# A change to a kernel

A Trainium2 kernel in raw Bass. Each change is traced through the code before it is run; then its result is given, and at the end why.

## The kernel

This version passes the check below. Parts that the changes do not touch are left out, as marked.

~~~python
from contextlib import ExitStack
import concourse.bass as bass
from concourse import mybir
P = 128
ALU = mybir.AluOpType
# ... lines 6 to 18 stand in the diff
    H1, H2 = w1.shape[1], w2.shape[1]
    M1, M2 = H1 // P, H2 // P
    PAIRS = N * (N - 1) // 2
    R = 2 * P
    ROUNDS = B // R
    assert D == P and B % (2 * R) == 0 and w1.shape[0] == 2 * D + PAIRS and N == VECTORS
    PASSES = ROUNDS // 2
    Q = 4
    UNITS = 2
    QS = P // (UNITS * Q)
    COLS = 15
    JG = -(-COLS // Q)
    count = [min(JG, COLS - g * JG) for g in range(Q)]
# ... lines 32 to 38 stand in the diff
    SLOT = 64
    assert QS * SLOT == 2 * 512 and PAIR <= SLOT
    NR = N - len(SPREAD)
    groups = [list(range(a, min(a + 4, NR))) for a in range(0, NR, 4)]
    NG = len(groups)
    X = len(SPREAD)
    V = tables[SPREAD[0] - 1].shape[0]
    KP = 125
    KH = 4
# ... lines 48 to 59 stand in the diff
        def ps(name, shape):
            return ctx.enter_context(nc.psum_tensor(name, shape, F32))
# ... lines 62 to 102 stand in the diff
        def split_count(n):
            return PIECES.index(n) + 1
        def piece(n, hi):
            if n < X:
                return (t_hi if hi else t_lo)[0:KP, T0[n]:T0[n + 1]].rearrange("p t d -> p (t d)")
            a, b = W_PIECES[n - X]
# ... lines 109 to 135 stand in the diff
        pads_zero = sem("pads_zero")
        dense_w_in = sem("dense_w_in")
        mlp_w_in = sem("mlp_w_in")
        dense_w_sum = sem("dense_w_sum")
        x_hi_made = sem("x_hi_made")
        x_lo_made = sem("x_lo_made")
        idx_in = [sem(f"idx_in{v}") for v in range(4)]
        dense_in = [sem(f"dense_in{u}") for u in range(2)]
        gathered = [[sem(f"gathered{u}_{k}") for k in range(NG)] for u in range(2)]
        tiles_begun = sem("tiles_begun")
        weights_left = sem("weights_left")
        pauses_begun = sem("pauses_begun")
        pauses_made = sem("pauses_made")
# ... lines 149 to 155 stand in the diff
        dots_done = sem("dots_done")
        inter_by_act = sem("inter_by_act")
        inter_by_dve = sem("inter_by_dve")
        quadrants_begun = sem("quadrants_begun")
        h1_done = sem("h1_done")
        relu1_done = sem("relu1_done")
        h2_done = sem("h2_done")
# ... lines 163 to 169 stand in the diff
            return isinstance(i, int)
        def items_made(i, r, k=0):
# ... lines 172 to 181 stand in the diff
                step((i, 1), (i, 0))
                step((i + 1, 0), (i, 1))
            last_step(PASSES - 1)
        block = ctx.enter_context(nc.Block())
        @block.sync
        def _(sp):
            def load_idx(i, v):
                sp.dma_start(idx[v][:], ids[bass.ds(i * (4 * P) + v * P, P), :]).then_inc(idx_in[v], 16)
            def load_dense(i, v):
                u = v % 2
                sp.dma_start(rows[u][:, 0, :], dense[bass.ds(i * (4 * P) + v * P, P), :]).then_inc(dense_in[u], 16)
            def load_table(n):
# ... lines 194 to 201 stand in the diff
                    load_dense(0, n)
                    load_idx(0, n + 1)
            load_idx(0, 3)
# ... lines 205 to 232 stand in the diff
            def pause(i, v, n):
                if static(i) and i == 0 and v == 0 and n == 0:
                    pool.wait_ge(ident_made, 1)
                else:
                    pool.wait_ge(pauses_made, i * (4 * PAUSES) + v * PAUSES + n)
                pool.sem_inc(pauses_begun, 1)
                pool.memset(unread, 0.0).then_inc(pauses_made, 1)
            def gather_tile(i, v, first):
                pool.wait_ge(idx_in[v], i * 16 + 16)
                pool.wait_ge(transposed, i * (4 * NG) + groups_of(v - 1))
                pool.sem_inc(tiles_begun, 1)
                for k, group in enumerate(groups):
                    for s in group:
                        if s == NR - 8 and first and v == 1:
                            pool.wait_ge(lo_made, split_count(DENSE_W))
                            pool.sem_inc(weights_left, 1)
                        if ORDER[s]:
# ... lines 250 to 262 stand in the diff
            pool.memset(ident[:], 1.0).then_inc(ident_set, 1)
            pool.wait_ge(ident_set, 1)
            pool.affine_select(out=ident[:], in_=ident[:], compare_op=ALU.is_equal, fill=0.0, base=0,
                               pattern=[[-1, P]], channel_multiplier=1).then_inc(ident_made, 1)
            for v in range(4):
                gather_tile(0, v, True)
            with pool.Fori(0, PASSES - 1) as i:
# ... lines 270 to 272 left out
        def _(pe):
            def transpose_rows(i, v, ks):
                u = v % 2
                for k in ks:
                    group = groups[k]
                    kk = v * NG + k
                    n_gathers = len([s for s in group if ORDER[s]])
                    pe.wait_ge(gathered[u][k], i * (32 * n_gathers) + (v // 2 + 1) * 16 * n_gathers)
                    if k == 0:
                        pe.wait_ge(dense_in[u], i * 32 + (v // 2 + 1) * 16)
                    freed = vecs_by_dve if kk % 2 else vecs_by_act
                    pe.wait_ge(freed, i * (2 * NG) + kk // 2 + 1)
# ... lines 285 to 291 stand in the diff
                    end = (v + 1) * NG
                    pe.wait_ge(vecs_by_act, i * (2 * NG) + (end + 1) // 2 + 1)
                    pe.wait_ge(vecs_by_dve, i * (2 * NG) + end // 2 + 1)
                    if v % 2 == 0:
                        pe.wait_ge(fetched, items_made(i, v // 2))
# ... lines 297 to 345 stand in the diff
                        pe.wait_ge(relu1_done, i * (2 * M1) + r * M1 + m - 1)
                    for at in range(3 * (JG + 1)):
                        if at < 2 * (JG + 1):
                            jj, w, x = at // 2, (w_hi, w_lo)[at % 2], x_hi
# ... lines 350 to 356 stand in the diff
            def layer2(i, r, m):
                if m == 0:
                    pe.wait_ge(mlp_w_in, 64)
                    pe.wait_ge(relu1_done, i * (2 * M1) + (r + 1) * M1)
                for k in range(M1):
                    last = pe.matmul(mlp_ps[m], w2_sb[:, k, m * P:(m + 1) * P], h1_sb[:, k, :],
                                     start=(k == 0), stop=(k == M1 - 1))
                last.then_inc(h2_done, 1)
            def layer3(i, r):
                pe.wait_ge(relu2_done, i * (2 * M2) + (r + 1) * M2)
                for k in range(M2):
                    last = pe.matmul(mlp_ps[0][0:1], w3_sb[:, k:k + 1], h2_sb[:, k, :],
# ... lines 369 to 423 stand in the diff
                transpose_rows(i, 2, range(NG))
                layer1(i, 0, 0)
                dots(i, 2, 0)
                layer1(i, 0, 1, 2)
                dots(i, 2, 1)
                transpose_rows(i, 3, (0, 1))
                layer1(i, 0, 3)
                transpose_rows(i, 3, (2,))
                layer2(i, 0, 0)
                layer2(i, 0, 1)
                transpose_rows(i, 3, (3, 4))
                dots(i, 3, 0)
                layer3(i, 0)
                dots(i, 3, 1)
                layer1(i, 1, *range(M1))
                layer2(i, 1, 0)
                layer2(i, 1, 1)
                layer3(i, 1)
            passes(pe, step, last_step)
        def copy_vecs(eng, copy, i, v, k, done):
            kk = v * NG + k
            a, n = groups[k][0], len(groups[k])
            eng.wait_ge(transposed, i * (4 * NG) + groups_of(0) + kk + 1)
            copy(vecs[v // 2][:, v % 2, :, a:a + n],
                 vec_ps[kk % 2][:, 0:n * P].rearrange("p (f b) -> p b f", f=n)).then_inc(done, 1)
        def products_of(q, a, n):
            o = q % 2 * N
            return dots_ps[q * 32:q * 32 + N, :, o + a:o + a + n].rearrange("p s j -> p j s")
        def inter_of(u, q, g, a, n):
            return inter[g * 32:g * 32 + N, a:a + n, u * (Q * QS) + q * QS:u * (Q * QS) + (q + 1) * QS]
        def in_turn(x):
# ... lines 455 to 467 stand in the diff
                if n == DENSE_W:
                    act.wait_ge(dense_w_sum, 1)
                nc.scalar.copy(piece(n, True), staged_piece(n)).then_inc(hi_made, 1)
            def take_vectors(i, v, *ks):
                for k in ks:
# ... lines 473 to 492 stand in the diff
                        act.wait_ge(mlp_w_in, 64)
                    act.wait_ge(h1_done, i * (2 * M1) + r * M1 + m + 1)
                    nc.scalar.activation(h1_sb[:, m, :], mlp_ps[m % 2], ACT.Relu,
                                         bias=b1_sb[:, m:m + 1]).then_inc(relu1_done, 1)
            def rectify2(i, r, *ms):
                for m in ms:
                    act.wait_ge(h2_done, i * (2 * M2) + r * M2 + M2)
                    nc.scalar.activation(h2_sb[:, m, :], mlp_ps[m], ACT.Relu,
                                         bias=b2_sb[:, m:m + 1]).then_inc(relu2_done, 1)
            def step(now, prev):
                i, r = now
# ... lines 504 to 552 stand in the diff
                take_products(i, 2, 0)
                rectify1(i, 0, 1, 2)
                take_products(i, 2, 1)
                take_vectors(i, 3, 1)
                rectify1(i, 0, 3)
                split_input(i, 2)
                rectify2(i, 0, 0, 1)
                take_vectors(i, 3, 3)
                take_products(i, 3, 0)
                take_products(i, 3, 1)
                split_input(i, 3)
                rectify1(i, 1, *range(M1))
                rectify2(i, 1, 0, 1)
# ... lines 566 to 598 stand in the diff
                dve.tensor_tensor(piece(n, False), staged_piece(n), piece(n, True).bitcast(F32),
                                  ALU.subtract).then_inc(lo_made, 1)
            def make_mask():
                dve.wait_ge(mask_begun, 1)
                dve.tensor_copy(mask_f, mask_i).then_inc(mask_steps, 1)
                dve.wait_ge(mask_steps, 1)
                for g in range(Q):
                    mine = slice(g * 32, (g + 1) * 32)
                    dve.tensor_scalar(mask_f[mine], mask_f[mine], -float(g * (32 + JG) + SECOND // 2), None,
                                      ALU.add).then_inc(mask_steps, 1)
                dve.wait_ge(mask_steps, Q + 1)
                dve.tensor_tensor(mask_f, mask_f, mask_f, ALU.mult).then_inc(mask_steps, 1)
                dve.wait_ge(mask_steps, Q + 2)
                dve.tensor_scalar(mask[:], mask_f, 40.0, None, ALU.is_gt).then_inc(mask_steps, 1)
                dve.wait_ge(mask_steps, Q + 3)
                dve.memset(inter[:], 0.0).then_inc(pads_zero, 1)
                dve.memset(vecs[0][:, :, :, N:], 0.0).then_inc(pads_zero, 1)
            def sum_dense_weights():
                dve.wait_ge(dense_w_in, 16)
                dve.wait_ge(staged[DENSE_W], 16)
                dense_part = staged_piece(DENSE_W)
                dve.tensor_tensor(dense_part, dense_part, w_dense2, ALU.add).then_inc(dense_w_sum, 1)
            def take_vectors(i, v, *ks):
                for k in ks:
                    assert (v * NG + k) % 2 == 1
# ... lines 624 to 630 stand in the diff
                        dve.copy_predicated(
                            inter_of(u, q, g, a, n),
# ... lines 633 to 691 stand in the diff
                take_vectors(i, 2, 1, 3)
                merge_products(i, 2, 0)
                merge_products(i, 2, 1)
                take_vectors(i, 3, 0, 2)
                split_input(i, 2)
                take_vectors(i, 3, 4)
                merge_products(i, 3, 0)
                keep_y(i, 0)
                merge_products(i, 3, 1)
                split_input(i, 3)
                keep_y(i, 1)
            passes(dve, step, last_step)
TABLES = [f"tbl_{f}" for f in range(26)]
INPUTS = ["r_dense_features", "ids", *TABLES, "W_top1", "b_top1", "W_top2", "b_top2", "W_top3"]
def columns_of_pairs():
    pairs = {}
    for c in range(15):
        for i in range(VECTORS):
            if 0 < (i - c) % VECTORS <= 13:
                pairs[i, c] = c
            elif 1 <= c <= 12 and i != c + 14:
                pairs[i, c] = c + 14
    assert len({frozenset(p) for p in ((i, j) for (i, _), j in pairs.items())}) == len(pairs) == 351
    return pairs
def lay_out_w1(w1):
    import numpy as np
    n, d = VECTORS, 128
    laid = np.zeros((128, 5, w1.shape[1]), w1.dtype)
    for (i, c), j in columns_of_pairs().items():
        g, jj = divmod(c, 4)
        a, b = sorted((ORDER[i], ORDER[j]))
        laid[32 * g + i, jj] = w1[d + a * n - a * (a + 1) // 2 + b - a - 1]
    laid[:, 4] = w1[:d]
    return laid.reshape(128, -1)
def kernel(**inputs):
    import numpy as np
    import concourse.bacc as bacc
    from concourse.bass_utils import run_bass_kernel_spmd
# ... lines 730 to 743 stand in the diff
~~~

## The check

Each version is built for the chip and then run in the instruction-level simulator with its race detector on. The run must end, and the outputs must be finite and agree with the reference within bounds. A version can fail by a data race, a semaphore race, a deadlock, NaN or inf, wrong values, a read of memory that it has not written, or a refusal by the build. The simulator fills memory that was never written with NaN and refuses most reads of bytes that still belong to an earlier tile.

## Change 1, to the kernel above

~~~diff
--- before.py
+++ after.py
@@ -6,13 +6,12 @@
 ACT = mybir.ActivationFunctionType
 F32 = mybir.dt.float32
 I32 = mybir.dt.int32
-F16 = mybir.dt.float16
 U32 = mybir.dt.uint32
 F32R = mybir.dt.float32r
 VECTORS = 27
-SPREAD = (1, 5, 6, 9, 14, 18, 24, 26, 2)
+SPREAD = (1, 5, 6, 9, 14, 18, 24, 26, 2, 8)
 ORDER = [f for f in range(VECTORS) if f not in SPREAD] + list(SPREAD)
-def dlrm_tower(nc, dense, ids, ids_spread_rows, tables, w1, w1_laid, b1, w2, b2, w3, out):
+def dlrm_tower(nc, dense, ids, ids_by_item, tables, w1, w1_laid, b1, w2, b2, w3, out):
     B, D = dense.shape
     F = len(tables)
     N = F + 1
@@ -32,7 +31,7 @@
     SECOND = 14
     merged = [(max(1, g * JG), min(12, g * JG + JG - 1) - max(1, g * JG) + 1) for g in range(Q)]
     PER_UNIT = Q * Q
-    NA, ND = UNITS * PER_UNIT + 1, UNITS * PER_UNIT
+    NA = ND = UNITS * PER_UNIT
     U = UNITS * 2
     NP = 32
     PAIR = 2 * N
@@ -48,12 +47,13 @@
     KT = [tables[f - 1].shape[0] // KP for f in SPREAD]
     T0 = [sum(KT[:n]) for n in range(X + 1)]
     LONG, SHORT = max(KT), min(KT)
-    assert all(tables[f - 1].shape[0] == KP * KT[n] and KT[n] in (LONG, SHORT) for n, f in enumerate(SPREAD))
-    assert KP * LONG <= 2048
-    halves = [-(-kt // KH) for kt in KT]
-    H0 = [sum(halves[:n]) for n in range(X + 1)]
+    assert all(tables[f - 1].shape[0] == KP * KT[n] for n, f in enumerate(SPREAD))
+    PARTS = [{8: ((0, 4), (4, 4)), 10: ((0, 3), (3, 3), (6, 2), (8, 2))}[kt] for kt in KT]
+    H0 = [sum(len(p) for p in PARTS[:n]) for n in range(X + 1)]
     H = H0[X]
-    assert X == 9 and NG == 5 and halves == [2] * 8 + [3]
+    RING = 3
+    NB = 2
+    assert X == 10 and NG == 5 and H % RING == 0 and X % NB == 0
     with ExitStack() as ctx:
         def sb(name, shape, dt=F32):
             return ctx.enter_context(nc.sbuf_tensor(name, shape, dt))
@@ -62,41 +62,37 @@
         def sem(name):
             return ctx.enter_context(nc.semaphore(name))
         ident = sb("ident", [P, P])
-        idx = [sb(f"idx{v}", [P, F], I32) for v in range(4)]
+        idx_sb = sb("idx_sb", [P, 4, NR - 1], I32)
+        idx = [idx_sb[:, v] for v in range(4)]
         rows = [sb(f"rows{u}", [P, NR, D]) for u in range(2)]
         vecs = [sb(f"vecs{s}", [P, 2, P, NP]) for s in range(2)]
-        inter = sb("inter", [P, JG + 1, P])
+        inter = sb("inter", [P, JG, P])
         x_hi = sb("x_hi", [P, JG + 1, R], F32R)
         x_lo = sb("x_lo", [P, JG + 1, R], F32R)
         w_hi = sb("w_hi", [P, JG + 1, H1], F32R)
         w_lo = sb("w_lo", [P, JG + 1, H1], F32R)
         w2_sb = sb("w2_sb", [P, M1, H2])
-        w3_sb = sb("w3_sb", [P, M2])
-        b1_sb = sb("b1_sb", [P, M1])
-        b2_sb = sb("b2_sb", [P, M2])
+        small = sb("small", [P, M1 + 2 * M2])
+        b1_sb, b2_sb, w3_sb = small[:, 0:M1], small[:, M1:M1 + M2], small[:, M1 + M2:]
         h1_sb = sb("h1_sb", [P, M1, R])
         h2_sb = h1_sb[:, 0:M2, :]
         w_dense1 = rows[1][:, NR - 8:NR - 4, :].rearrange("p s d -> p (s d)")
         w_dense2 = rows[1][:, NR - 4:NR, :].rearrange("p s d -> p (s d)")
         assert H1 == 4 * D
-        ids_wide = sb("ids_wide", [P, 2 * B], F16)
-        ids_i = ids_wide[32:32 + X].bitcast(I32)
-        y_sb = ids_wide[32:33].bitcast(F32)
-        ids_t = ids_wide[0:X, 0:B + R]
-        pick = ids_wide[0:X, B + R:B + R + X * P].rearrange("p (k q) -> p k q", q=P)
-        unread = ids_wide[64:P, 0:8 * P].bitcast(F32)
-        pick_f = vecs[0][:].rearrange("p t b n -> p (t b n)")[0:X, 0:X * P].rearrange("p (k q) -> p k q", q=P)
+        ids_sb = sb("ids_sb", [P, NB, R], I32)
+        y_wide = sb("y_wide", [P, 2 * R])
+        y_sb = y_wide[0:1].rearrange("p (r n) -> p r n", r=2)
+        unread = y_wide[64:P]
         row_of_i = [inter[:, n, 0:kt].bitcast(I32) for n, kt in enumerate((LONG, SHORT))]
         mask_i = inter[:, 2, 0:JG].bitcast(I32)
         mask_f = inter[:, 3, 0:JG]
-        row_of = {kt: sb(f"row_of{kt}", [P, kt]) for kt in (LONG, SHORT)}
         t_hi = sb("t_hi", [P, T0[X], D], F32R)
         t_lo = sb("t_lo", [P, T0[X], D], F32R)
         mask = sb("mask", [P, JG], I32)
-        onehot = [[sb(f"onehot{b}_{h}", [P, KH, R], F32R) for h in range(2)] for b in range(2)]
+        onehot = [sb(f"onehot{n}", [P, KH, R], F32R) for n in range(RING)]
         W_PIECES = ((0, 2), (4, 5), (2, 4))
         FIRST_W, DENSE_W, LAST_W = range(X, X + 3)
-        PIECES = [0, 1, 2, 3, 4, 5, DENSE_W, 6, 7, 8, FIRST_W, LAST_W]
+        PIECES = [0, 1, 2, 3, 4, 5, DENSE_W, *range(6, X), FIRST_W, LAST_W]
         N_PIECES = X + len(W_PIECES)
         SIZE = SHORT * D
         assert 8 * SIZE <= 2 * P * NP and SIZE == 2 * H1 == M1 * R and sorted(PIECES) == list(range(N_PIECES))
@@ -109,27 +105,24 @@
             return (w_hi if hi else w_lo)[:, a:b, :].rearrange("p j n -> p (j n)")
         def staged_piece(n):
             if n < X:
-                at = n % 8 * SIZE
+                at = (n if n < 8 else (n - 8) * 2) * SIZE
                 return vecs[1][:].rearrange("p t b n -> p (t b n)")[0:KP, at:at + KT[n] * D]
             if n == DENSE_W:
                 return w_dense1
             return h1_sb[:].rearrange("p m r -> p (m r)")
         vec_ps = [ps(f"vec_ps{k}", [P, 512]) for k in range(2)]
         dots_ps = ps("dots_ps", [P, QS, SLOT])
-        ids_ps = ps("ids_ps", [P, 512])[:, 0:R]
+        row_ps = ps("row_ps", [P, 512])
+        row_of = {LONG: row_ps[:, 0:LONG], SHORT: row_ps[:, LONG:LONG + SHORT]}
         fetch_ps = ps("fetch_ps", [P, 512])[:, 0:R]
         mlp_ps = [ps(f"mlp_ps{m}", [P, 512])[:, 0:R] for m in range(2)]
         ident_set = sem("ident_set")
         ident_made = sem("ident_made")
-        picks_zero = sem("picks_zero")
-        picks_made = sem("picks_made")
-        picks_cast = sem("picks_cast")
         rows_counted = sem("rows_counted")
         rows_cast = sem("rows_cast")
+        ids_in = [sem(f"ids_in{n}") for n in range(NB)]
         mask_begun = sem("mask_begun")
         mask_steps = sem("mask_steps")
-        ids_in = sem("ids_in")
-        ids_cast = sem("ids_cast")
         staged = [sem(f"staged{n}") for n in range(N_PIECES)]
         hi_made = sem("hi_made")
         lo_made = sem("lo_made")
@@ -149,7 +142,6 @@
         transposed = sem("transposed")
         vecs_by_act = sem("vecs_by_act")
         vecs_by_dve = sem("vecs_by_dve")
-        ids_spread = sem("ids_spread")
         compared = sem("compared")
         onehot_used = sem("onehot_used")
         fetched = sem("fetched")
@@ -163,7 +155,8 @@
         relu2_done = sem("relu2_done")
         y_done = sem("y_done")
         y_kept = sem("y_kept")
-        out_written = sem("out_written")
+        y_free = sem("y_free")
+        out_written = [sem(f"out_written{r}") for r in range(2)]
         def groups_of(tiles):
             return (tiles + 2) * NG
         def static(i):
@@ -172,10 +165,10 @@
             return i * (2 * X) + (r + 1) * X + k
         def halves_made(i, r, k=0):
             return i * (2 * H) + (r + 1) * H + H0[k]
-        def buffer(k, h):
-            return onehot[(k + h // 2) % 2][h % 2]
-        def blocks_of(k, h):
-            return range(h * KH, min(h * KH + KH, KT[k]))
+        def part_buffer(k, h):
+            return onehot[(H0[k] + h) % RING]
+        def ids_count(i, r, k):
+            return i * (2 * (X // NB) * 16) + ((r + 1) * (X // NB) + k // NB + 1) * 16
         def passes(eng, step, last_step):
             step((0, 0), None)
             with eng.Fori(0, PASSES - 1) as i:
@@ -194,8 +187,17 @@
                 src = tables[SPREAD[n] - 1].rearrange("(p t) d -> p (t d)", t=KT[n])
                 for a, b in ((0, 112), (112, KP)):
                     sp.dma_start(staged_piece(n)[a:b], src[a:b]).then_inc(staged[n], 16)
+            def load_ids(i, r, k):
+                r, k = r + k // X, k % X
+                if not (static(i) and i == 0 and r == -1 and k < NB):
+                    done = halves_made(i, r) + H0[k - NB + 1] if k >= NB else halves_made(i, r) - H + H0[X + k - NB + 1]
+                    sp.wait_ge(compared, done)
+                sp.dma_start(ids_sb[0:KP, k % NB, :],
+                             ids_by_item[k:k + 1, bass.ds((i * 2 + r + 1) * R, R)].to_broadcast([KP, R])).then_inc(
+                    ids_in[k % NB], 16)
             load_idx(0, 0)
-            sp.dma_start(ids_i[:], ids_spread_rows).then_inc(ids_in, 16)
+            for k in range(NB):
+                load_ids(0, -1, k)
             for n in range(8):
                 load_table(n)
                 if n < 2:
@@ -205,28 +207,49 @@
             sp.dma_start(staged_piece(DENSE_W), w1_laid[:, 4 * H1:5 * H1]).then_inc(staged[DENSE_W], 16)
             sp.dma_start(w_dense2, w1[D + PAIRS:2 * D + PAIRS, :]).then_inc(dense_w_in, 16)
             sp.dma_start(staged_piece(FIRST_W), w1_laid[:, 0:2 * H1]).then_inc(staged[FIRST_W], 16)
-            sp.wait_ge(lo_made, split_count(1))
-            load_table(8)
+            for k in range(NB, X + NB):
+                load_ids(0, -1, k)
+                for n in range(8, X):
+                    if k == n - 3:
+                        sp.wait_ge(lo_made, split_count((n - 8) * 2 + 1))
+                        load_table(n)
             with nc.allow_non_contiguous_dma(reason="a few hundred numbers, once"):
-                sp.dma_start(b1_sb[:], b1.rearrange("(m p) -> p m", p=P)).then_inc(mlp_w_in, 16)
-                sp.dma_start(b2_sb[:], b2.rearrange("(m p) -> p m", p=P)).then_inc(mlp_w_in, 16)
-                sp.dma_start(w3_sb[:], w3.rearrange("(m p) o -> p (m o)", p=P)).then_inc(mlp_w_in, 16)
+                sp.dma_start(b1_sb, b1.rearrange("(m p) -> p m", p=P)).then_inc(mlp_w_in, 16)
+                sp.dma_start(b2_sb, b2.rearrange("(m p) -> p m", p=P)).then_inc(mlp_w_in, 16)
+                sp.dma_start(w3_sb, w3.rearrange("(m p) o -> p (m o)", p=P)).then_inc(mlp_w_in, 16)
             sp.dma_start(w2_sb[:], w2.rearrange("(m p) n -> p m n", p=P)).then_inc(mlp_w_in, 16)
             sp.wait_ge(lo_made, split_count(FIRST_W))
             sp.dma_start(staged_piece(LAST_W), w1_laid[:, 2 * H1:4 * H1]).then_inc(staged[LAST_W], 16)
-            def refill(i, v, more):
+            def refill(i, v):
                 sp.wait_ge(transposed, i * (4 * NG) + groups_of(v + 1))
                 load_dense(*((i, v + 2) if v < 2 else (i + 1, v - 2)))
-                if more:
-                    load_idx(i + 1, v)
-            with sp.Fori(0, PASSES - 1) as i:
-                for v in range(4):
-                    refill(i, v, True)
+                load_idx(i + 1, v)
+            def write_y(i, r):
+                sp.wait_ge(y_kept, i * 2 + r + 1)
+                sp.dma_start(out[bass.ds((i * 2 + r) * R, R), :].rearrange("t o -> o t"), y_sb[:, r, :]).then_inc(
+                    out_written[r], 16)
+            def step(now, prev):
+                i, r = now
+                for k in range(NB, X + NB):
+                    load_ids(i, r, k)
+                    if k == 4:
+                        refill(i, r * 2)
+                    if k == 6:
+                        refill(i, r * 2 + 1)
+                if prev:
+                    write_y(*prev)
+            def last_step(i):
+                write_y(i, 0)
+                write_y(i, 1)
+            for r in range(2):
+                sp.sem_inc(out_written[r], 16)
+            passes(sp, step, last_step)
+            for r in range(2):
+                sp.wait_ge(out_written[r], 16 + 16 * PASSES)
+            for n in range(NB):
+                sp.wait_ge(ids_in[n], 16 * (ROUNDS * (X // NB) + 1))
             for v in range(2):
-                refill(PASSES - 1, v, False)
-            sp.wait_ge(y_kept, ROUNDS)
-            sp.dma_start(out.rearrange("t o -> o t"), y_sb[:]).then_inc(out_written, 16)
-            sp.wait_ge(out_written, 16)
+                sp.wait_ge(idx_in[v], 16 * (PASSES + 1))
         @block.gpsimd
         def _(pool):
             PAUSES = NR - 1
@@ -250,13 +273,9 @@
                             f = ORDER[s]
                             nc.gpsimd.indirect_dma_start(
                                 out=rows[v % 2][:, s, :], out_offset=None, in_=tables[f - 1][:, :],
-                                in_offset=bass.IndirectOffsetOnAxis(ap=idx[v][:, f - 1:f].bitcast(U32), axis=0),
+                                in_offset=bass.IndirectOffsetOnAxis(ap=idx[v][:, s - 1:s].bitcast(U32), axis=0),
                             ).then_inc(gathered[v % 2][k], 16)
                             pause(i, v, s - 1)
-            pool.memset(pick_f[:], 0.0).then_inc(picks_zero, 1)
-            pool.wait_ge(picks_zero, 1)
-            pool.affine_select(out=pick_f[:], in_=pick_f[:], compare_op=ALU.not_equal, fill=1.0, base=0,
-                               pattern=[[-1, X], [0, P]], channel_multiplier=1).then_inc(picks_made, 1)
             for n, kt in enumerate((LONG, SHORT)):
                 pool.iota(row_of_i[n], pattern=[[1, kt]], base=0, channel_multiplier=kt).then_inc(rows_counted, 1)
             pool.iota(mask_i, pattern=[[-1, JG]], base=0, channel_multiplier=1).then_inc(mask_begun, 1)
@@ -285,7 +304,7 @@
                     for n, s in enumerate(group):
                         last = pe.transpose(vec_ps[kk % 2][:, n * P:(n + 1) * P], rows[u][:, s, :], ident[:])
                     last.then_inc(transposed, 1)
-            def dots(i, v, u, spread=None):
+            def dots(i, v, u):
                 vs = vecs[v // 2][:, v % 2]
                 first = static(i) and i == 0 and v == 0
                 if u == 0:
@@ -297,49 +316,33 @@
                     if first:
                         pe.wait_ge(pads_zero, 2)
                 if not (first and u == 0):
-                    pe.wait_ge(inter_by_act, i * (4 * NA) + v * NA + u * (1 + PER_UNIT))
+                    pe.wait_ge(inter_by_act, i * (4 * NA) + v * NA + u * PER_UNIT)
                     pe.wait_ge(inter_by_dve, i * (4 * ND) + v * ND + u * PER_UNIT)
                 for h in range(2):
-                    if h and spread:
-                        pe.wait_ge(compared, spread[2])
                     for n in range(QS):
                         b = u * UNITS * 2 * QS + h * 2 * QS + n * 2
                         last = pe.matmul(dots_ps[h * 64:h * 64 + 64, n, 0:PAIR],
                                          vs[:, b:b + 2, :].rearrange("p b f -> p (b f)"), vs[:, b:b + 2, 0:N],
                                          start=True, stop=True)
-                        if h and spread and n == 0:
-                            spread_ids(*spread[:2])
                     last.then_inc(dots_done, 1)
-            def spread_ids(round_, k):
-                pe.matmul(ids_ps, pick[:, k, :], ids_t[:, bass.ds(round_ * R, R)],
-                          start=True, stop=True).then_inc(ids_spread, 1)
-            def fetch(k, items, halves_before, spread=None):
-                for h in range(halves[k]):
-                    pe.wait_ge(compared, halves_before + h + 1)
-                    if h == 0:
-                        if not (static(items) and items == 0):
-                            pe.wait_ge(fetched, items)
-                    if h == halves[k] - 1 and spread:
-                        pe.wait_ge(compared, spread[2])
-                    for n, t in enumerate(blocks_of(k, h)):
+            def fetch(i, r, k):
+                items, before = items_made(i, r, k), halves_made(i, r, k)
+                for h, (a, n) in enumerate(PARTS[k]):
+                    pe.wait_ge(compared, before + h + 1)
+                    if h == 0 and not (static(items) and items == 0):
+                        pe.wait_ge(fetched, items)
+                    for t in range(a, a + n):
                         for part in (t_hi, t_lo):
-                            last = pe.matmul(fetch_ps, part[0:KP, T0[k] + t, :], buffer(k, h)[0:KP, n, :],
+                            last = pe.matmul(fetch_ps, part[0:KP, T0[k] + t, :], part_buffer(k, h)[0:KP, t - a, :],
                                              start=(t == 0 and part is t_hi),
                                              stop=(t == KT[k] - 1 and part is t_lo))
-                            if spread and h == halves[k] - 1 and n == 0 and part is t_hi:
-                                spread_ids(*spread[:2])
                     last.then_inc(onehot_used, 1)
-            def spread_of(i, r, k):
-                return i * 2 + r + 1 + k // X, k % X, halves_made(i, r + k // X, k % X)
-            def fetch_item(i, r, k):
-                spread = {0: 1, 1: 3, 3: 4, 4: 6, 6: 8, 8: 9}
-                fetch(k, items_made(i, r, k), halves_made(i, r, k), spread_of(i, r, spread[k]) if k in spread else None)
             def layer1(i, r, *ms):
-                tiles = i * 4 + (r + 1) * 2
+                parts = i * 8 + (r + 1) * 4
                 for m in ms:
                     if m == 0:
                         pe.wait_ge(lo_made, N_PIECES)
-                        pe.wait_ge(x_hi_made, tiles)
+                        pe.wait_ge(x_hi_made, parts)
                         if not (static(i) and i == 0 and r == 0):
                             pe.wait_ge(y_kept, i * 2 + r)
                     elif m >= 2:
@@ -350,7 +353,7 @@
                         else:
                             jj, w, x = at - 2 * (JG + 1), w_hi, x_lo
                             if m == 0 and jj == 0:
-                                pe.wait_ge(x_lo_made, tiles)
+                                pe.wait_ge(x_lo_made, parts)
                         last = pe.matmul(mlp_ps[m % 2], w[:, jj, m * P:(m + 1) * P], x[:, jj, :],
                                          start=(at == 0), stop=(at == 3 * (JG + 1) - 1))
                     last.then_inc(h1_done, 1)
@@ -369,55 +372,50 @@
                                      start=(k == 0), stop=(k == M2 - 1))
                 last.then_inc(y_done, 1)
             pe.sem_inc(transposed, groups_of(0))
-            pe.wait_ge(picks_cast, 1)
-            pe.wait_ge(ids_cast, 1)
-            spread_ids(0, 0)
             def step(now, prev):
                 i, r = now
                 v = r * 2
                 if prev:
                     transpose_rows(i, v, (0, 1))
-                    fetch_item(i, r, 0)
+                    fetch(i, r, 0)
                     transpose_rows(i, v, (2, 3, 4))
                     layer1(*prev, 0)
                 else:
                     for k in range(X):
-                        pe.wait_ge(compared, H0[k + 1])
-                        if k == X - 1:
-                            pe.wait_ge(ids_cast, 2)
-                        spread_ids((k + 1) // X, (k + 1) % X)
                         pe.wait_ge(lo_made, split_count(k))
-                        fetch(k, k, H0[k])
+                        fetch(0, -1, k)
                         if k == 4:
                             pe.wait_ge(ident_made, 1)
-                        if k >= 4:
+                        if 4 <= k < 9:
                             transpose_rows(i, v, (k - 4,))
-                    fetch_item(i, r, 0)
-                dots(i, v, 0, spread_of(i, r, 2))
-                fetch_item(i, r, 1)
+                    fetch(i, r, 0)
+                dots(i, v, 0)
+                fetch(i, r, 1)
                 if prev:
                     layer1(*prev, 1)
                     layer1(*prev, 2)
                 else:
                     transpose_rows(i, v + 1, (0, 1))
-                fetch_item(i, r, 2)
+                fetch(i, r, 2)
                 dots(i, v, 1)
                 if prev:
                     transpose_rows(i, v + 1, (0, 1))
+                fetch(i, r, 3)
+                if prev:
                     layer1(*prev, 3)
                 transpose_rows(i, v + 1, (2, 3, 4))
-                fetch_item(i, r, 3)
-                dots(i, v + 1, 0, spread_of(i, r, 5))
-                fetch_item(i, r, 4)
+                fetch(i, r, 4)
+                dots(i, v + 1, 0)
+                fetch(i, r, 5)
                 if prev:
                     layer2(*prev, 0)
-                fetch_item(i, r, 5)
-                dots(i, v + 1, 1, spread_of(i, r, 7))
-                fetch_item(i, r, 6)
+                fetch(i, r, 6)
+                dots(i, v + 1, 1)
+                fetch(i, r, 7)
                 if prev:
                     layer2(*prev, 1)
-                fetch_item(i, r, 7)
-                fetch_item(i, r, 8)
+                fetch(i, r, 8)
+                fetch(i, r, 9)
                 if prev:
                     layer3(*prev)
             def last_step(i):
@@ -455,13 +453,11 @@
             return x.rearrange("p (h s two) -> p h two s", two=2, s=QS)
         @block.scalar
         def _(act):
-            def copy_fetched(slot, k, halves_used):
-                act.wait_ge(onehot_used, halves_used)
-                nc.scalar.copy(vecs[slot][:, :, :, NR + k],
-                               fetch_ps.rearrange("p (t b) -> p t b", t=2)).then_inc(fetched, 1)
-            def copy_items(i, r, *ks):
+            def copy_fetched(i, r, *ks):
                 for k in ks:
-                    copy_fetched((r + 1) % 2, k, halves_made(i, r, k) + halves[k])
+                    act.wait_ge(onehot_used, halves_made(i, r, k) + len(PARTS[k]))
+                    nc.scalar.copy(vecs[(r + 1) % 2][:, :, :, NR + k],
+                                   fetch_ps.rearrange("p (t b) -> p t b", t=2)).then_inc(fetched, 1)
             act.sem_inc(vecs_by_act, 1)
             def split(n):
                 act.wait_ge(staged[n], 32 if n < X else 16)
@@ -473,20 +469,20 @@
                     assert (v * NG + k) % 2 == 0
                     copy_vecs(act, nc.scalar.copy, i, v, k, vecs_by_act)
             def take_products(i, v, u):
-                if u == 0:
-                    if not (static(i) and i == 0 and v == 0):
-                        act.wait_ge(x_lo_made, i * 4 + v)
-                    nc.scalar.copy(inter[:, JG, :].rearrange("p (h two s) -> p h two s", two=2, s=QS),
-                                   in_turn(vecs[v // 2][:, v % 2, :, 0])).then_inc(inter_by_act, 1)
+                if u == 0 and not (static(i) and i == 0 and v == 0):
+                    act.wait_ge(x_lo_made, i * 8 + v * 2)
                 for q in range(Q):
                     act.wait_ge(dots_done, i * (8 * UNITS) + v * 2 * UNITS + u * 2 + q // 2 + 1)
                     for g in range(Q):
                         nc.scalar.copy(inter_of(u, q, g, 0, count[g]),
                                        products_of(q, g * JG, count[g])).then_inc(inter_by_act, 1)
             def split_input(i, v):
+                mine = slice((v % 2) * P, (v % 2 + 1) * P)
+                nc.scalar.copy(x_hi[:, JG, mine].rearrange("p (h two s) -> p h two s", two=2, s=QS),
+                               in_turn(vecs[v // 2][:, v % 2, :, 0])).then_inc(x_hi_made, 1)
                 act.wait_ge(inter_by_act, i * (4 * NA) + (v + 1) * NA)
                 act.wait_ge(inter_by_dve, i * (4 * ND) + (v + 1) * ND)
-                nc.scalar.copy(x_hi[:, :, (v % 2) * P:(v % 2 + 1) * P], inter[:]).then_inc(x_hi_made, 1)
+                nc.scalar.copy(x_hi[:, 0:JG, mine], inter[:]).then_inc(x_hi_made, 1)
             def rectify1(i, r, *ms):
                 for m in ms:
                     if m == 0:
@@ -504,49 +500,49 @@
                 v = r * 2
                 if prev:
                     take_vectors(i, v, 0)
-                    copy_items(i, r, 0)
+                    copy_fetched(i, r, 0)
                     take_vectors(i, v, 2, 4)
                     rectify1(*prev, 0)
                 else:
                     for n in range(2):
                         split(n)
                     for n in range(X):
-                        copy_fetched(0, n, H0[n + 1])
+                        copy_fetched(0, -1, n)
                         if n + 2 < X:
                             if n + 2 == 6:
                                 split(DENSE_W)
                             split(n + 2)
-                        if n in (4, 6):
+                        if n in (4, 6, 8):
                             take_vectors(i, v, n - 4)
-                    take_vectors(i, v, 4)
                     split(FIRST_W)
-                    copy_items(i, r, 0)
+                    copy_fetched(i, r, 0)
                     act.wait_ge(pads_zero, 1)
                 take_products(i, v, 0)
-                copy_items(i, r, 1)
+                copy_fetched(i, r, 1)
                 if prev:
                     rectify1(*prev, 1, 2)
                 else:
                     take_vectors(i, v + 1, 1)
-                copy_items(i, r, 2)
+                copy_fetched(i, r, 2)
                 take_products(i, v, 1)
                 if prev:
                     take_vectors(i, v + 1, 1)
-                    rectify1(*prev, 3)
                 else:
                     split(LAST_W)
+                copy_fetched(i, r, 3)
+                if prev:
+                    rectify1(*prev, 3)
                 split_input(i, v)
                 take_vectors(i, v + 1, 3)
-                copy_items(i, r, 3)
+                copy_fetched(i, r, 4)
                 take_products(i, v + 1, 0)
-                copy_items(i, r, 4)
-                copy_items(i, r, 5)
+                copy_fetched(i, r, 5, 6)
                 take_products(i, v + 1, 1)
-                copy_items(i, r, 6)
+                copy_fetched(i, r, 7)
                 if prev:
                     rectify2(*prev, 0, 1)
                 split_input(i, v + 1)
-                copy_items(i, r, 7, 8)
+                copy_fetched(i, r, 8, 9)
             def last_step(i):
                 take_vectors(i, 2, 0, 2, 4)
                 rectify1(i, 0, 0)
@@ -566,33 +562,23 @@
             passes(act, step, last_step)
         @block.vector
         def _(dve):
-            def compare(k, items, halves_before):
-                kt = KT[k]
-                for h in range(halves[k]):
+            def compare(i, r, k, first=0, last=None):
+                r, k = r + k // X, k % X
+                before = halves_made(i, r, k)
+                for h, (a, n) in list(enumerate(PARTS[k]))[first:last]:
                     if h == 0:
-                        dve.wait_ge(ids_spread, items + 1)
-                    if h == 2:
-                        dve.wait_ge(onehot_used, halves_before - 1)
-                    elif not (static(items) and items < 2):
-                        dve.wait_ge(onehot_used, halves_before + h - (2 if k == 0 or (k, h) == (1, 0) else 3))
-                    n = len(blocks_of(k, h))
+                        dve.wait_ge(ids_in[k % NB], ids_count(i, r, k))
+                    if not (static(before) and before + h < RING):
+                        dve.wait_ge(onehot_used, before + h - RING + 1)
                     dve.tensor_tensor(
-                        buffer(k, h)[0:KP, 0:n],
-                        ids_ps[0:KP].rearrange("p (o r) -> p o r", o=1).to_broadcast([KP, n, R]),
-                        row_of[kt][0:KP, h * KH:h * KH + n].rearrange("p (t o) -> p t o", o=1).to_broadcast([KP, n, R]),
+                        part_buffer(k, h)[0:KP, 0:n],
+                        ids_sb[0:KP, k % NB, :].rearrange("p (o r) -> p o r", o=1).to_broadcast([KP, n, R]),
+                        row_of[KT[k]][0:KP, a:a + n].rearrange("p (t o) -> p t o", o=1).to_broadcast([KP, n, R]),
                         ALU.is_equal).then_inc(compared, 1)
-            def compare_items(i, r, *ks):
-                for k in ks:
-                    compare(k % X, items_made(i, r, k), halves_made(i, r + k // X, k % X))
             dve.sem_inc(vecs_by_dve, 1)
             dve.wait_ge(rows_counted, 2)
             for n, kt in enumerate((LONG, SHORT)):
-                dve.tensor_copy(row_of[kt][:], row_of_i[n]).then_inc(rows_cast, 1)
-            dve.wait_ge(picks_made, 1)
-            dve.tensor_copy(pick, pick_f).then_inc(picks_cast, 1)
-            dve.memset(ids_t[:, B:], 0.0)
-            dve.wait_ge(ids_in, 16)
-            dve.tensor_copy(ids_t[:, 0:R], ids_i[:, 0:R]).then_inc(ids_cast, 1)
+                dve.tensor_copy(row_of[kt], row_of_i[n]).then_inc(rows_cast, 1)
             dve.wait_ge(rows_cast, 2)
             def split(n):
                 dve.wait_ge(hi_made, split_count(n))
@@ -624,7 +610,7 @@
                     copy_vecs(dve, dve.tensor_copy, i, v, k, vecs_by_dve)
             def merge_products(i, v, u):
                 for q in range(Q):
-                    dve.wait_ge(inter_by_act, i * (4 * NA) + v * NA + 1 + u * PER_UNIT + (q + 1) * Q)
+                    dve.wait_ge(inter_by_act, i * (4 * NA) + v * NA + u * PER_UNIT + (q + 1) * Q)
                     dve.sem_inc(quadrants_begun, 1)
                     for g, (c, n) in enumerate(merged):
                         a = c - g * JG
@@ -633,59 +619,73 @@
                             mask[g * 32:g * 32 + N, a:a + n].rearrange("p (j s) -> p j s", s=1).to_broadcast([N, n, QS]),
                             products_of(q, c + SECOND, n)).then_inc(inter_by_dve, 1)
             def split_input(i, v):
-                dve.wait_ge(x_hi_made, i * 4 + v + 1)
                 mine = slice((v % 2) * P, (v % 2 + 1) * P)
-                dve.tensor_tensor(x_lo[:, :, mine], inter[:], x_hi[:, :, mine].bitcast(F32),
+                dve.wait_ge(x_hi_made, i * 8 + v * 2 + 1)
+                turned = [x[:, JG, mine].rearrange("p (h two s) -> p h two s", two=2, s=QS) for x in (x_hi, x_lo)]
+                dve.tensor_tensor(turned[1], in_turn(vecs[v // 2][:, v % 2, :, 0]), turned[0].bitcast(F32),
+                                  ALU.subtract).then_inc(x_lo_made, 1)
+                dve.wait_ge(x_hi_made, i * 8 + v * 2 + 2)
+                dve.tensor_tensor(x_lo[:, 0:JG, mine], inter[:], x_hi[:, 0:JG, mine].bitcast(F32),
                                   ALU.subtract).then_inc(x_lo_made, 1)
             def keep_y(i, r):
                 dve.wait_ge(y_done, i * 2 + r + 1)
-                dve.tensor_copy(in_turn(y_sb[:, bass.ds((i * 2 + r) * R, R)]),
+                dve.wait_ge(out_written[r], i * 16 + 16)
+                dve.sem_inc(y_free, 1)
+                dve.tensor_copy(in_turn(y_sb[:, r, :]),
                                 mlp_ps[0][0:1].rearrange("p (h two s) -> p h two s", two=2, s=QS)).then_inc(y_kept, 1)
             def step(now, prev):
                 i, r = now
                 v = r * 2
                 if prev:
                     take_vectors(i, v, 1, 3)
-                    compare_items(i, r, 1, 2)
+                    compare(i, r, 1)
+                    compare(i, r, 2, 0, 1)
                 else:
-                    compare(0, 0, 0)
+                    compare(0, -1, 0)
                     make_mask()
-                    dve.tensor_copy(ids_t[:, R:B], ids_i[:, R:B]).then_inc(ids_cast, 1)
                     for k in range(X):
                         if k == 5:
                             sum_dense_weights()
                         if k == 6:
                             split(DENSE_W)
                         split(k)
+                        compare(0, -1, k, 2)
                         if k + 1 < X:
-                            compare(k + 1, k + 1, H0[k + 1])
-                        if k == 6:
-                            take_vectors(i, v, 1)
+                            compare(0, -1, k + 1, 0, 2)
+                        if k in (6, 8):
+                            take_vectors(i, v, k - 5)
                     dve.wait_ge(lo_made, split_count(X - 1))
                     dve.memset(vecs[1][:, :, :, N:], 0.0)
-                    compare_items(i, r, 0)
-                    take_vectors(i, v, 3)
-                    compare_items(i, r, 1, 2)
+                    compare(i, r, 0)
+                    compare(i, r, 1)
                     split(FIRST_W)
+                    compare(i, r, 2, 0, 1)
                 merge_products(i, v, 0)
                 if not prev:
                     take_vectors(i, v + 1, 0)
-                compare_items(i, r, 3)
+                compare(i, r, 2, 1)
+                compare(i, r, 3)
+                compare(i, r, 4, 0, 1)
                 merge_products(i, v, 1)
                 if prev:
                     take_vectors(i, v + 1, 0)
                 else:
                     split(LAST_W)
+                compare(i, r, 4, 1)
                 take_vectors(i, v + 1, 2)
                 split_input(i, v)
                 take_vectors(i, v + 1, 4)
-                compare_items(i, r, 4, 5)
+                compare(i, r, 5)
+                compare(i, r, 6, 0, 1)
                 merge_products(i, v + 1, 0)
-                compare_items(i, r, 6, 7)
+                compare(i, r, 6, 1)
+                compare(i, r, 7)
+                compare(i, r, 8, 0, 1)
                 merge_products(i, v + 1, 1)
-                compare_items(i, r, 8)
+                compare(i, r, 8, 1)
+                compare(i, r, 9)
+                compare(i, r, 10)
                 split_input(i, v + 1)
-                compare_items(i, r, 9)
                 if prev:
                     keep_y(*prev)
             def last_step(i):
@@ -730,14 +730,17 @@
     nc = bacc.Bacc("TRN2", target_bir_lowering=False, num_devices=1, dynamic_dma_scratch_size=2048)
     given = {name: np.ascontiguousarray(inputs[name]) for name in INPUTS}
     given["W_top1_laid"] = lay_out_w1(given["W_top1"])
-    given["ids_spread"] = np.ascontiguousarray(given["ids"][:, [f - 1 for f in SPREAD]].T)
+    ids = given["ids"]
+    given["ids"] = np.concatenate([ids, ids[:256]])[:, [f - 1 for f in ORDER[1:VECTORS - len(SPREAD)]]]
+    given["ids_by_item"] = np.concatenate([ids, ids[:256]])[:, [f - 1 for f in SPREAD]].T
+    given = {name: np.ascontiguousarray(a) for name, a in given.items()}
     arrays, aps = {}, {}
     for name, a in given.items():
         arrays[f"in_{name}"] = a
         aps[name] = nc.dram_tensor(f"in_{name}", a.shape, mybir.dt.from_np(a.dtype), kind="ExternalInput").ap()
     batch = aps["r_dense_features"].shape[0]
     out = nc.dram_tensor("out", (batch, 1), F32, kind="ExternalOutput").ap()
-    dlrm_tower(nc, aps["r_dense_features"], aps["ids"], aps["ids_spread"], [aps[t] for t in TABLES], aps["W_top1"],
+    dlrm_tower(nc, aps["r_dense_features"], aps["ids"], aps["ids_by_item"], [aps[t] for t in TABLES], aps["W_top1"],
                aps["W_top1_laid"], aps["b_top1"], aps["W_top2"], aps["b_top2"], aps["W_top3"], out)
     r = run_bass_kernel_spmd(nc, [arrays], core_ids=[0])
     return r.results[0]["out"]
~~~

### Trace

1. Hunks in order.
- Constants: `F16` goes; `SPREAD` gains 8, so X=10, NR=17, groups 4,4,4,4,1, NG=5.
- `NA = ND = 32`.
- `PARTS` replaces `halves`; `RING=3`, `NB=2`.
- SBUF: `idx_sb`, `inter` without slot JG, `small`, `ids_sb` (I32), `y_wide`, three `onehot`; `row_of` leaves SBUF.
- `staged_piece`: tables 8, 9 at offsets 0 and 2*SIZE.
- PSUM: `row_ps` replaces `ids_ps` and holds `row_of`.
- Semaphores: `ids_in[2]`, `y_free`, `out_written[2]`; pick semaphores and `ids_spread` go.
- Helpers `part_buffer`, `ids_count`.
- SP: `load_ids`, `refill`, `write_y`, final waits.
- Pool: index column `s - 1`; pick setup goes.
- PE: `spread_ids` goes, new `fetch`, `parts`, new order.
- ACT: `copy_fetched`, two-part `split_input`, new order.
- DVE: new `compare`, `split_input`, `keep_y`, order.
- Host: `ids`, `ids_by_item` extended by 256 rows.

2. Constants. SIZE = M1*R = 2*H1 = 1024, so SHORT=8. The old `halves == [2]*8+[3]` gives tables 0..7 KT=8. `H % 3 == 0` with table 8 of KT=10 needs table 9 of KT=10: H=24, H0=0,2,..,16,20,24. Table sizes are not printed. Tables 8, 9 occupy staged elements 0..1280 and 2048..3328; the waits on `split_count(1)`=2 and `split_count(3)`=4 free exactly pieces 0,1 and 2,3. PSUM banks: 2+2+1+1+2=8.

3. SBUF bytes per partition. ident 512, idx_sb 256, rows 17408, vecs 65536, inter 2048, x 10240, w 20480, h1 4096, w2 (M2=2) 4096, small 32, ids_sb 2048, y_wide 2048, t_hi/t_lo T0=84: 86016, mask 16, onehot 12288. Total 227120, plus 2048 scratch 229168. The Trainium skill, "SBUF — State Buffer", gives 224 KiB = 229376 active. It fits, by at most 208 bytes; 32-byte rounding adds only 16 for `mask`.

4. Compare operands. `ids_sb` is I32 in SBUF, `row_of` F32 in PSUM, written by DVE with a 4-byte dtype, `rows_cast` waited to 2. The Trainium skill, "PSUM — Partial Sum Buffer", allows VectorE one PSUM tensor input; there is one. No other engine touches `row_ps`. Ids below 1250 convert exactly.

5. `ids_in`. Item k of round r uses slot k%2; `ids_count(0,-1,0)`=16, k=2 gives 32, (0,0,0) gives 96, the sixth load on slot 0. Before overwriting, `load_ids` waits `compared` for H0[k-1], the end of item k-2, which also proves the earlier DMA on that semaphore landed. For wrapped k=0: `halves_made - 24 + H0[9]`=20, the end of item 8. Can SP starve in the last step? It loads (i,1,10) and (i,1,11) as round r=1 items 0,1, needing items 8, 9 of the prior round; DVE supplies both. Column `(i*2+r+1)*R` reaches B..B+256, covered by the extension. Slot total: 1+5 in the prologue, 5 for each of ROUNDS-1 steps, equal to 5*ROUNDS+1, the final wait.

6. One-hot ring. `compare` of global part p waits `onehot_used >= p-2`, meaning part p-3, same buffer as H%3=0, is consumed. PE waits `compared >= p+1`. Prologue: `compare(0,-1,8,0,2)` gives parts 16,17; after `split(8)`, parts 18,19; part 19 needs PE to use part 16, which needs `lo_made` of table 8, done just before. Table 8 loads at k=5, table 9 at k=6, after compares of items 3, 4, early enough. No cycle.

7. Steady deadlock test. DVE `compare(1)` follows `take_vectors(1,3)`; its parts need fetch 0, earlier on PE. `compare(2,0,1)` (part 4) needs part 1. After `merge(v,0)`: part 5 needs fetch 1; parts 6,7 need parts 3,4, fetch 2 before `dots(v,1)`; part 8 needs part 5, whose compare is done. After `merge(v,1)`: part 9 needs fetch 3, which follows transposes (v+1,0..1), freed by earlier copies. `layer1(prev,3)` needs only relu. Parts 10..12 need up to part 9 (fetch 4), before `dots(v+1,0)`. Parts 13..16 need fetch 5, 6; later parts need fetch 7..9, with ACT copying 5,6 before `take_products(v+1,1)` and 7 after it. `rectify2` sits before copies 8,9; fetch 8 needs copy 7 only, fetch 9 needs copy 8, after `rectify2` and ACT `split_input`, which needs `layer2(1)` and `merge(v+1,1)`, both earlier. `compare(10)` needs part 22 used, inside fetch 9, so reachable. SP `refill` at k=4 waits for tile v transposed; DVE needs ids 5 later than that. At k=6 it waits tile v+1; ids 7 is needed after `merge(v+1,0)`. The chain closes.

8. SP refills. Step (i,0) refills v=0,1; (i,1) refills v=2,3. The final step (PASSES-1,0) loads dense 2,3 and idx(PASSES,0..1), rows B..B+256, present in the extension. `idx[v]` is overwritten after tile v is transposed, so its gathers completed. Is `idx_in` overtaken before Pool's wait? The reload follows the transposes that depend on those gathers, which follow the wait. Final count 16*(PASSES+1) matches. Columns: `ORDER[1:17]` maps slot s to column s-1.

9. y. `out_written[r]` starts at 16; `keep_y(i,r)` waits i*16+16, the previous write of that half. `write_y(i,r)` waits `y_kept`, raised after that wait, so its increment follows it. SP's `sem_inc` precedes any DMA on that semaphore. `write_y(prev)` stands after load k=11, and `keep_y(prev)` ends the DVE step: no cycle. `unread` is partitions 64..127, disjoint from `y_sb`.

10. New first copy in ACT `split_input`, with no wait of its own. It reads `vecs[..,0]`, written by group 0's copy. For odd v that is DVE (kk=5v odd); ACT earlier waited `dots_done` of tile v, and dots waited `vecs_by_dve`, so ordered. It writes `x_hi[:, JG, mine]`, read by `layer1` of the previous round. For tile v ACT has run `rectify1(*prev,3)`, which waits `h1_done` for the last layer1 matmul; closed. In `last_step`, `rectify1(i,0,3)` precedes `split_input(i,2)`. The DVE read of the earlier `x_hi` is covered by `take_products` waiting `x_lo_made >= i*8+v*2`.

11. DVE `split_input` now reads `vecs[v//2][:, v%2,:,0]` late. Who overwrites it? Group 0's copy of tile v+4. Even v: ACT copies tile v+4 after `take_products(v+1,0)` waited `x_lo_made` for both parts of v. Odd v: DVE itself, after later waits on `transposed`, with PE having waited `x_lo_made` in layer1 of that round beforehand. Its write of `x_lo` follows `x_hi_made`, hence layer1. `parts` = i*8+(r+1)*4 counts two per tile; `inter_by_act` thresholds drop the extra 1 consistently.

12. `copy_fetched` into the other `vecs` slot. Copy 0 of step r writes `vecs[(r+1)%2]` column NR, last read by the prior round's dots, earlier on PE than fetch 0. In step (0,0) it follows `lo_made` waits: the DVE memset of `vecs[1]` follows `split_count(9)` and precedes `compare(0,0,0)`. Does anything wait for that memset? It has no increment; dots of tile 2 follow `vecs_by_dve` increments issued later on DVE's in-order queue. `vecs[1]` staged reads by `split(9)` finish before `compared` of that compare.

13. Removed waits. `picks_cast`, `ids_cast`, `ids_spread` guarded only removed buffers. `pick_f` no longer writes `vecs[0]`; column 26 is now written by fetch item 9. `row_of_i` in `inter` is read before `rows_cast`, ahead of the memset. The first SP loop (lines 194 to 201) is partly context; its order is as printed.

14. Weighing. No certain fault appears. The riskiest points are the small SBUF margin and the wait-free `x_hi[:, JG]` copy, which `act.wait_ge(h1_done, ...)` in `rectify1(*prev, 3)` closes. The version should pass.

Verdict before the run: it passes the check (chance of passing: 66 in 100).

### Result

The version passed the check. It also gave the right result on a Trainium2 chip.

## Why change 1 passed

A near version failed with a semaphore race:

~~~text
SemaphoreRace: The program ends on core 0 but no engine of the core is ordered after these semaphore increments. Wait for each on core 0 before the program ends (a plain Pool drain also waits for Pool's own DMAs):
  semaphore $105 ids_in1: SP (I-403) (incremented it to 656)
  semaphore $130 idx_in1: SP (I-361) (incremented it to 80)
~~~

From that version to this one:

~~~diff
--- before.py
+++ after.py
@@ -247,4 +247,8 @@
             for r in range(2):
                 sp.wait_ge(out_written[r], 16 + 16 * PASSES)
+            for n in range(NB):
+                sp.wait_ge(ids_in[n], 16 * (ROUNDS * (X // NB) + 1))
+            for v in range(2):
+                sp.wait_ge(idx_in[v], 16 * (PASSES + 1))
         @block.gpsimd
         def _(pool):
~~~

The weak place is the end of SP's program. The change makes `step` prefetch with no last-trip guard: the old `if more:` around `load_idx` is gone. The message's 656 = 16*41 and 80 = 16*5 fit ROUNDS=8 and PASSES=4.

The final step (3,0) runs `load_ids` for k=10 and 11, items 0 and 1 of a round that is never fetched. DVE's `compare(i, r, 10)` waits for item 0 on `ids_in[0]`. No compare takes item 1, so the 41st load on `ids_in[1]` has no waiter: likely I-403, at 656. `refill(3, 1)` issues `load_idx(4, 1)`, the fifth load on `idx_in[1]` and the ids of a pass beyond the last: likely I-361, at 80.

The rule comes from the message: some engine of the core must be ordered after every DMA's semaphore increment before the program ends, and a wait for each does that. The closing lines `sp.wait_ge(ids_in[n], 16 * (ROUNDS * (X // NB) + 1))` and `sp.wait_ge(idx_in[v], 16 * (PASSES + 1))` wait for exactly 656 and 80.

The message omits `idx_in0`, which also reaches 80. The printed lines do not show why, and Pool's loop body is left out. The near version on a chip: not run.

The trace in hindsight. Steps 5 and 8 came nearest: they matched both final counts but missed that these waits alone cover the surplus loads on `ids_in1` and `idx_in1`. Step 14 ranked other risks first.

Step 5 says "loads (i,1,10) and (i,1,11)". The final step is (3,0), so the calls are (3,0,10) and (3,0,11). Step 7 says "fetch 8 needs copy 7 only"; it also waits `compared` for parts 16 to 19.

The total of 229168 bytes recounts, and the build settles that it fits. Step 3 inferred M2=2 and guessed 32-byte rounding. Step 2 inferred table sizes from asserts. Step 8 rested on Pool's left-out loop.

To carry over. When a change drops the last-trip guard on a prefetch in a raw Bass loop, list the DMAs of the final trip that no consumer waits for. Check that a wait for each such semaphore's full count stands before the program ends.
